# A change to a kernel

A Trainium2 kernel in raw Bass. Each change is traced through the code before it is run; then its result is given, and at the end why.

## The kernel

This version passes the check below.

~~~python
from contextlib import ExitStack
import concourse.bass as bass
from concourse import mybir
F32 = mybir.dt.float32
F32R = mybir.dt.float32r
I32 = mybir.dt.int32
ALU = mybir.AluOpType
ACT = mybir.ActivationFunctionType
AX_X = mybir.AxisListType.X
P = 128
BANK = 512
EPS = 1e-5
DMA_INC = 16
HALF_LOWEST = -3.0e38
class Shapes:
    def __init__(self, x_tiles, ctx_t, w_proj, w_out, mask):
        self.tiles = x_tiles.shape[0]
        self.model_t = x_tiles.shape[2]
        self.model = self.model_t * P
        self.ctx_t = ctx_t.shape[1]
        self.toks = ctx_t.shape[2]
        self.batches, self.keys = mask.shape
        self.heads = w_proj.shape[0]
        self.dim = w_proj.shape[3]
        self.dim_t = self.dim // P
        self.row = self.heads * self.keys
        self.half = self.row // 2
        self.key_t = -(-self.row // P)
        self.per_batch = self.tiles // self.batches
        assert self.toks == self.batches * self.keys and self.half <= BANK and self.heads % 2 == 0
        assert 2 * self.toks <= BANK and self.model <= BANK and self.dim_t == self.model_t == 4
        assert self.batches == 2
    def key_rows(self, j):
        return min(P, self.row - j * P)
def transposes_during(s):
    plan, j = [], 0
    for h in range(s.heads + 1):
        ready = []
        while j < s.key_t and j * P + s.key_rows(j) <= s.keys * h:
            ready += [(j, b) for b in range(s.batches)]
            j += 1
        plan.append(ready)
    return plan
def build(nc, x_tiles, x_rows, ctx_t, wk, wq_t, wv, wo, mask, gamma, beta, out):
    s = Shapes(x_tiles, ctx_t, wk, wo, mask)
    T, H, USES = s.tiles, s.heads, 2 * s.heads
    W_RING, XT_RING, X_RING, XS_RING, OUT_RING = 3, 2, 3, 3, 3
    CHUNK = 2
    CHUNKS = T // CHUNK
    WARM_UP = 8
    plan = transposes_during(s)
    groups = [g for part in plan for g in part]
    group_no = {g: n for n, g in enumerate(groups)}
    with ExitStack() as stack:
        def sb(name, shape, dt=F32):
            return stack.enter_context(nc.sbuf_tensor(name, shape, dt))
        def sem(name):
            return stack.enter_context(nc.semaphore(name))
        ctx_sb = sb("ctx_sb", [P, s.ctx_t, s.toks])
        ctx_split = sb("ctx_split", [P, s.ctx_t, 2 * s.toks], F32R)
        identity = sb("identity", [P, P])
        gamma_sb = sb("gamma_sb", [P, s.model])
        beta_sb = sb("beta_sb", [P, s.model])
        mask_sb = sb("mask_sb", [P, s.toks], I32)
        mask_low = sb("mask_low", [P, s.toks])
        mask_bias = sb("mask_bias", [P, s.batches, s.row])
        minus_half = sb("minus_half", [P, 1])
        zeros = sb("zeros", [P, s.model], mybir.dt.bfloat16)
        with ExitStack() as raw:
            w_proj_sb = [raw.enter_context(nc.sbuf_tensor(f"w_proj{n}", [P, s.ctx_t, s.dim], F32))
                         for n in range(W_RING)]
            w_out_sb = [raw.enter_context(nc.sbuf_tensor(f"w_out{n}", [P, s.dim_t, s.model], F32))
                        for n in range(W_RING)]
        w_proj_lo = [sb(f"w_proj_lo{n}", [P, s.ctx_t, s.dim], F32R) for n in range(W_RING)]
        w_out_lo = [sb(f"w_out_lo{n}", [P, s.dim_t, s.model], F32R) for n in range(W_RING)]
        kv_t = [sb(f"kv_t{n}", [P, s.dim_t, 2 * s.toks], F32R) for n in range(2)]
        rest = [sb(f"rest{n}", [P, 2, s.toks]) for n in range(2)]
        w_out_hi1 = sb("w_out_hi1", [P, s.dim_t, s.model], F32R)
        a_hi = sb("a_hi", [P, s.model_t, s.batches, s.row], F32R)
        a_lo = sb("a_lo", [P, s.model_t, s.batches, s.row], F32R)
        vw_hi = sb("vw_hi", [P, s.batches, s.key_t, s.model], F32R)
        vw_lo = sb("vw_lo", [P, s.batches, s.key_t, s.model], F32R)
        xt_in = [sb(f"xt_in{n}", [P, CHUNK, s.model]) for n in range(XT_RING)]
        with ExitStack() as early:
            w_proj_hi = [early.enter_context(nc.sbuf_tensor(f"w_proj_hi{n}", [P, s.ctx_t, s.dim], F32R))
                         for n in range(2)]
        x_in = [sb(f"x_in{n}", [P, CHUNK, s.model]) for n in range(X_RING)]
        assert X_RING * CHUNK * s.model == 2 * s.ctx_t * s.dim
        xt_hi = [sb(f"xt_hi{n}", [P, s.model_t, P], F32R) for n in range(XS_RING)]
        xt_lo = [sb(f"xt_lo{n}", [P, s.model_t, P], F32R) for n in range(XS_RING)]
        prob1 = sb("prob1", [P, s.row])
        neg_max = [sb(f"neg_max{n}", [P, H]) for n in range(2)]
        sums = [sb(f"sums{n}", [P, H]) for n in range(2)]
        inv_sums = sb("inv_sums", [P, H])
        stats = sb("stats", [P, 6])
        mean_var = [sb(f"mean_var{n}", [P, 2]) for n in range(2)]
        var_eps = sb("var_eps", [P, 1])
        rstd = sb("rstd", [P, 1])
        with nc.sbuf_tensor("w_out_hi0", [P, s.dim_t, s.model], F32R) as w_out_hi0, \
                nc.sbuf_tensor("vw_t", [P, s.model_t, s.batches, s.row], F32) as vw_t:
            w_out_hi = [w_out_hi0, w_out_hi1]
        masked = [sb(f"masked{n}", [P, s.row]) for n in range(2)]
        prob = [sb("prob0", [P, s.row]), prob1]
        assert 3 * s.row <= s.dim_t * s.model
        pt_hi = [sb(f"pt_hi{n}", [P, s.key_t, P], F32R) for n in range(2)]
        pt_lo = [sb(f"pt_lo{n}", [P, s.key_t, P], F32R) for n in range(2)]
        resid = sb("resid", [P, s.model])
        centred = [sb(f"centred{n}", [P, s.model]) for n in range(2)]
        out_sb = [sb(f"out_sb{n}", [P, s.model]) for n in range(OUT_RING)]
        pairs = [stack.enter_context(nc.psum_tensor(f"pair{n}", [P, 2, 512], F32)) for n in range(4)]
        ps_scores = pairs[1::-1]
        ps_pt = pairs[2]
        ps_out = pairs[3]
        ps_proj = pairs[0:2]
        ps_outp = pairs[2:4]
        def ps_vw(h, b):
            return (ps_proj if h < H else ps_outp)[1][:, b, :]
        ld_ctx, ld_mask, ld_gamma, ld_beta = sem("ld_ctx"), sem("ld_mask"), sem("ld_gamma"), sem("ld_beta")
        ld_first = [sem(f"ld_first{n}") for n in range(s.dim_t)]
        ld_second = [sem(f"ld_second{n}") for n in range(2)]
        ld_w_proj = [sem(f"ld_w_proj{n}") for n in range(W_RING)]
        ld_w_out = [sem(f"ld_w_out{n}") for n in range(W_RING)]
        ld_xt = [sem(f"ld_xt{n}") for n in range(XT_RING)]
        ld_x = [sem(f"ld_x{n}") for n in range(X_RING)]
        stored = [sem(f"stored{n}") for n in range(OUT_RING)]
        pe_proj, pe_outp, pe_vw = sem("pe_proj"), sem("pe_outp"), sem("pe_vw")
        pe_scores, pe_pt, pe_out = sem("pe_scores"), sem("pe_pt"), sem("pe_out")
        act_ctx_hi, act_first_hi, act_p_hi, act_o_hi = sem("act_ctx_hi"), sem("act_first_hi"), sem("act_p_hi"), sem("act_o_hi")
        act_kv_hi, act_a_hi, act_vw_t, act_vw_hi = sem("act_kv_hi"), sem("act_a_hi"), sem("act_vw_t"), sem("act_vw_hi")
        act_xt_hi, act_exp, act_pt_hi = sem("act_xt_hi"), sem("act_exp"), sem("act_pt_hi")
        dve_mask, dve_ctx_lo, dve_first_lo, dve_o_lo = sem("dve_mask"), sem("dve_ctx_lo"), sem("dve_first_lo"), sem("dve_o_lo")
        dve_kv_lo, dve_rest = sem("dve_kv_lo"), sem("dve_rest")
        dve_a_lo, dve_vw_t, dve_vw_lo = sem("dve_a_lo"), sem("dve_vw_t"), sem("dve_vw_lo")
        dve_masked, dve_max, dve_inv, dve_prob = sem("dve_masked"), sem("dve_max"), sem("dve_inv"), sem("dve_prob")
        dve_pt_lo, dve_resid, dve_stats, dve_mv = sem("dve_pt_lo"), sem("dve_resid"), sem("dve_stats"), sem("dve_mv")
        dve_centred, dve_zero, dve_last = sem("dve_centred"), sem("dve_zero"), sem("dve_last")
        pool_const, pool_p_lo, pool_xt_lo = sem("pool_const"), sem("pool_p_lo"), sem("pool_xt_lo")
        pool_ve, pool_rstd, pool_scaled, pool_out = sem("pool_ve"), sem("pool_rstd"), sem("pool_scaled"), sem("pool_out")
        def use(n, ring):
            return DMA_INC * (n // ring + 1)
        def first(pair):
            return pair[:, :, 0:s.toks]
        def second(pair):
            return pair[:, :, s.toks:2 * s.toks]
        def by_batch(ap):
            return ap.rearrange("p m (b k) -> p m b k", b=s.batches)
        def head_cols(t, half, h):
            return t[:, 2 * half:2 * half + 2, :, h * s.keys:(h + 1) * s.keys]
        def tile_cols(w, m):
            return w[:, :, m * P:(m + 1) * P]
        def half_cols(w, half):
            return w[:, :, 2 * half * P:2 * (half + 1) * P]
        kv_scale = [float(s.dim) ** -0.5] * H + [1.0] * H
        block = stack.enter_context(nc.Block())
        @block.sync
        def _(sp):
            xt_v = x_tiles.rearrange("t p k q -> p t (k q)")
            x_v = x_rows.rearrange("(t p) n -> p t n", p=P)
            def load_xt(c):
                if c >= XT_RING:
                    sp.wait_ge(act_xt_hi, CHUNK * (c - XT_RING + 1))
                    sp.wait_ge(pool_xt_lo, CHUNK * (c - XT_RING + 1))
                sp.dma_start(xt_in[c % XT_RING][:, :, :], xt_v[:, CHUNK * c:CHUNK * (c + 1), :])\
                  .then_inc(ld_xt[c % XT_RING], DMA_INC)
            def load_x(c):
                if c >= X_RING:
                    sp.wait_ge(dve_resid, CHUNK * (c - X_RING + 1))
                sp.dma_start(x_in[c % X_RING][:, :, :], x_v[:, CHUNK * c:CHUNK * (c + 1), :])\
                  .then_inc(ld_x[c % X_RING], DMA_INC)
            def load_w_proj(u):
                src = (wk, wv)[u // H][u % H]
                if u >= W_RING:
                    sp.wait_ge(pe_proj, 2 * (u - W_RING + 1))
                if u == 0:
                    for m in range(s.dim_t):
                        sp.dma_start(tile_cols(w_proj_sb[0], m), tile_cols(src, m)).then_inc(ld_first[m], DMA_INC)
                elif u == 1:
                    for half in range(2):
                        sp.dma_start(half_cols(w_proj_sb[1], half), half_cols(src, half))\
                          .then_inc(ld_second[half], DMA_INC)
                else:
                    sp.dma_start(w_proj_sb[u % W_RING][:, :, :], src).then_inc(ld_w_proj[u % W_RING], DMA_INC)
            def load_w_out(u):
                src = (wq_t, wo)[u // H][u % H]
                if u >= W_RING:
                    sp.wait_ge(pe_outp, 2 * (u - W_RING + 1))
                sp.dma_start(w_out_sb[u % W_RING][:, :, :], src).then_inc(ld_w_out[u % W_RING], DMA_INC)
            sp.dma_start(ctx_sb[:, :, :], ctx_t).then_inc(ld_ctx, DMA_INC)
            load_w_proj(0)
            for u in range(USES):
                if u + 1 < USES:
                    load_w_proj(u + 1)
                load_w_out(u)
                if u == 1:
                    sp.dma_start(gamma_sb[:, :], gamma.partition_broadcast(P)).then_inc(ld_gamma, DMA_INC)
                    sp.dma_start(beta_sb[:, :], beta.partition_broadcast(P)).then_inc(ld_beta, DMA_INC)
                if H <= u < H + XT_RING:
                    load_xt(u - H)
            sp.wait_ge(pe_proj, 2 * USES)
            for c in range(X_RING):
                load_x(c)
            for i in range(T + OUT_RING):
                if i % CHUNK == 0 and XT_RING + i // CHUNK < CHUNKS:
                    load_xt(XT_RING + i // CHUNK)
                if i % CHUNK == 0 and i >= 2 * CHUNK and X_RING <= i // CHUNK + 1 < CHUNKS:
                    load_x(i // CHUNK + 1)
                t = i - OUT_RING
                if t >= 0:
                    if t < T - 1:
                        sp.wait_ge(pool_out, t + 1)
                    else:
                        sp.wait_ge(dve_last, 1)
                    sp.dma_start(out[t * P:(t + 1) * P, :], out_sb[t % OUT_RING][:, :])\
                      .then_inc(stored[t % OUT_RING], DMA_INC)
            for n in range(OUT_RING):
                sp.wait_ge(stored[n], DMA_INC * len(range(n, T, OUT_RING)))
        @block.tensor
        def _(pe):
            def short_product(pair, bank, w_hi, w_lo, moving, m, tiles):
                cols = slice(m * P, (m + 1) * P)
                steps = [(w, n, k) for k in range(tiles) for w, n in ((w_hi, 2 * s.toks), (w_lo, s.toks))]
                steps[-2:] = steps[:-3:-1]
                for at, (w, n, k) in enumerate(steps):
                    mm = pe.matmul(pair[:, bank, 0:n], w[:, k, cols], moving[:, k, 0:n],
                                   start=(at == 0), stop=(at == len(steps) - 1))
                return mm
            def project(u):
                for m in range(s.dim_t):
                    half = m // 2
                    if u == 0:
                        pe.wait_ge(act_first_hi, m + 1)
                        pe.wait_ge(dve_first_lo, m + 1)
                    elif m % 2 == 0:
                        pe.wait_ge(act_p_hi, 2 * (u - 1) + half + 1)
                        pe.wait_ge(pool_p_lo, 2 * (u - 1) + half + 1)
                        pe.wait_ge(dve_kv_lo, 2 * (u - 1) + half + 1)
                    if m == 2 and u > H + 1:
                        pe.wait_ge(dve_vw_lo, sum(len(part) for part in plan[:u - 1 - H]))
                    mm = short_product(ps_proj[half], m % 2, w_proj_hi[u % 2], w_proj_lo[u % W_RING],
                                       ctx_split, m, s.ctx_t)
                    if m % 2:
                        mm.then_inc(pe_proj, 1)
            def out_product(u):
                pe.wait_ge(dve_kv_lo, 2 * (u + 1))
                for m in range(s.model_t):
                    half = m // 2
                    if m % 2 == 0:
                        pe.wait_ge(act_o_hi, 2 * u + half + 1)
                        pe.wait_ge(dve_o_lo, 2 * u + half + 1)
                        if 0 < u <= H:
                            pe.wait_ge(dve_a_lo, 2 * (u - 1) + half + 1)
                        elif u > H:
                            pe.wait_ge(dve_vw_t, 2 * (u - 1 - H) + half + 1)
                    mm = short_product(ps_outp[half], m % 2, w_out_hi[u % 2], w_out_lo[u % W_RING],
                                       kv_t[u % 2], m, s.dim_t)
                    if m % 2:
                        mm.then_inc(pe_outp, 1)
                    if m == 1 and u >= H:
                        transpose_vw(u - H)
            def transpose_vw(h):
                for j, b in plan[h]:
                    n, rows = group_no[j, b], s.key_rows(j)
                    pe.wait_ge(dve_vw_t, 2 * h)
                    if n >= 2:
                        pe.wait_ge(dve_vw_lo, n - 1)
                    if h < H - 1:
                        pe.wait_ge(dve_kv_lo, 2 * (H + h + 2))
                    elif h == H - 1:
                        pe.wait_ge(dve_masked, 1)
                    for m in range(s.model_t):
                        mm = pe.transpose(ps_vw(h, b)[0:rows, m * P:(m + 1) * P],
                                          vw_t[:, m, b, j * P:j * P + rows], identity[:, :])
                    mm.then_inc(pe_vw, 1)
            def scores(i):
                b = i // s.per_batch
                pe.wait_ge(act_xt_hi, i + 1)
                pe.wait_ge(pool_xt_lo, i + 1)
                if i >= 2:
                    pe.wait_ge(dve_masked, i - 1)
                hi, lo = xt_hi[i % XS_RING], xt_lo[i % XS_RING]
                passes = [(hi, a_hi), (hi, a_lo), (lo, a_hi)]
                for k in range(s.model_t):
                    for n, (xs, a) in enumerate(passes):
                        for half in range(2):
                            mm = pe.matmul(ps_scores[i % 2][:, half, 0:s.half], xs[:, k, :],
                                           a[:, k, b, half * s.half:(half + 1) * s.half],
                                           start=(k == 0 and n == 0),
                                           stop=(k == s.model_t - 1 and n == len(passes) - 1))
                mm.then_inc(pe_scores, 1)
            def transpose_prob(i):
                pe.wait_ge(dve_prob, i + 1)
                if i >= 1:
                    pe.wait_ge(dve_pt_lo, 2 * i)
                for j in range(s.key_t):
                    rows = s.key_rows(j)
                    mm = pe.transpose(ps_pt[0:rows, j // 4, (j % 4) * P:(j % 4 + 1) * P],
                                      prob[i % 2][:, j * P:j * P + rows], identity[:, :])
                mm.then_inc(pe_pt, 1)
            def out_rows(i):
                b = i // s.per_batch
                pe.wait_ge(dve_pt_lo, 2 * (i + 1))
                if i >= 2:
                    pe.wait_ge(dve_resid, i - 1)
                hi, lo = pt_hi[i % 2], pt_lo[i % 2]
                passes = [(hi, vw_hi), (hi, vw_lo), (lo, vw_hi)]
                for j in range(s.key_t):
                    rows = s.key_rows(j)
                    for n, (ps, v) in enumerate(passes):
                        mm = pe.matmul(ps_out[:, i % 2, 0:s.model], ps[0:rows, j, :], v[0:rows, b, j, :],
                                       start=(j == 0 and n == 0),
                                       stop=(j == s.key_t - 1 and n == len(passes) - 1))
                mm.then_inc(pe_out, 1)
            pe.wait_ge(dve_zero, 1)
            for _ in range(WARM_UP):
                pe.matmul(pairs[3][:, 0, 0:s.model], zeros[:, 0:P], zeros[:, :], start=True, stop=True)
            pe.wait_ge(dve_ctx_lo, 1)
            project(0)
            for u in range(USES):
                if u + 1 < USES:
                    project(u + 1)
                if u == USES - 1:
                    pe.wait_ge(dve_a_lo, 2 * H)
                    pe.wait_ge(dve_kv_lo, 2 * USES)
                    scores(0)
                out_product(u)
                if u == H:
                    pe.wait_ge(pool_const, 2)
            scores(1)
            pe.wait_ge(dve_vw_t, 2 * H)
            transpose_vw(H)
            transpose_prob(0)
            for i in range(2, T - 1):
                scores(i)
                if i == 2:
                    pe.wait_ge(dve_vw_lo, len(groups))
                if i < T - 2:
                    out_rows(i - 2)
                    transpose_prob(i - 1)
            scores(T - 1)
            transpose_prob(T - 3)
            out_rows(T - 4)
            transpose_prob(T - 2)
            out_rows(T - 3)
            transpose_prob(T - 1)
            out_rows(T - 2)
            out_rows(T - 1)
        @block.scalar
        def _(act):
            act.dma_start(mask_sb[:, :], mask.rearrange("b k -> (b k)").partition_broadcast(P)).then_inc(ld_mask, DMA_INC)
            def round_first_weights():
                for m in range(s.dim_t):
                    act.wait_ge(ld_first[m], DMA_INC)
                    act.activation(tile_cols(w_proj_hi[0], m), tile_cols(w_proj_sb[0], m), ACT.Copy)\
                       .then_inc(act_first_hi, 1)
            def round_w_proj(u):
                for half in range(2):
                    if u == 1:
                        act.wait_ge(ld_second[half], DMA_INC)
                    elif half == 0:
                        act.wait_ge(ld_w_proj[u % W_RING], use(u - (W_RING if u % W_RING < 2 else 0), W_RING))
                    if u >= 2 and half == 0:
                        act.wait_ge(pe_proj, 2 * (u - 1))
                    act.activation(half_cols(w_proj_hi[u % 2], half), half_cols(w_proj_sb[u % W_RING], half),
                                   ACT.Copy).then_inc(act_p_hi, 1)
            def round_w_out(u):
                act.wait_ge(ld_w_out[u % W_RING], use(u, W_RING))
                if u >= 2:
                    act.wait_ge(pe_outp, 2 * (u - 1))
                for half in range(2):
                    act.activation(half_cols(w_out_hi[u % 2], half), half_cols(w_out_sb[u % W_RING], half),
                                   ACT.Copy).then_inc(act_o_hi, 1)
            def round_kv(u):
                if u >= 2:
                    act.wait_ge(pe_outp, 2 * (u - 1))
                for half in range(2):
                    act.wait_ge(pe_proj, 2 * u + half + 1)
                    act.activation(kv_t[u % 2][:, 2 * half:2 * half + 2, 0:s.toks], first(ps_proj[half]),
                                   ACT.Copy, scale=kv_scale[u]).then_inc(act_kv_hi, 1)
            def take_out_product(u, half):
                act.wait_ge(pe_outp, 2 * u + half + 1)
                to, done = (a_hi, act_a_hi) if u < H else (vw_t, act_vw_t)
                act.activation(head_cols(to, half, u % H), by_batch(first(ps_outp[half])), ACT.Copy).then_inc(done, 1)
            def split_vw(h):
                for j, b in plan[h]:
                    rows = s.key_rows(j)
                    act.wait_ge(pe_vw, group_no[j, b] + 1)
                    act.activation(vw_hi[0:rows, b, j, :], ps_vw(h, b)[0:rows, 0:s.model], ACT.Copy)\
                       .then_inc(act_vw_hi, 1)
            def split_xt(i):
                c = i // CHUNK
                act.wait_ge(ld_xt[c % XT_RING], use(c, XT_RING))
                if i >= XS_RING:
                    act.wait_ge(pe_scores, i - XS_RING + 1)
                act.activation(xt_hi[i % XS_RING][:, :, :],
                               xt_in[c % XT_RING][:, i % CHUNK, :].rearrange("p (k q) -> p k q", q=P),
                               ACT.Copy).then_inc(act_xt_hi, 1)
            def exps(i):
                act.wait_ge(dve_max, i + 1)
                for h in range(H):
                    cols = slice(h * s.keys, (h + 1) * s.keys)
                    e = act.activation(prob[i % 2][:, cols], masked[i % 2][:, cols], ACT.Exp,
                                       bias=neg_max[i % 2][:, h:h + 1], accum_out=sums[i % 2][:, h:h + 1])
                e.then_inc(act_exp, 1)
            def split_pt(i):
                act.wait_ge(pe_pt, i + 1)
                if i >= 2:
                    act.wait_ge(pe_out, i - 1)
                full = s.row // P
                act.activation(pt_hi[i % 2][:, 0:full, :],
                               ps_pt[:, 0, :].rearrange("p (j q) -> p j q", q=P), ACT.Copy).then_inc(act_pt_hi, 1)
                act.activation(pt_hi[i % 2][0:s.row % P, full, :], ps_pt[0:s.row % P, 1, 0:P],
                               ACT.Copy).then_inc(act_pt_hi, 1)
            early_xt = [u for u in range(H + 1, USES) if not plan[u - H]][:XS_RING]
            assert len(early_xt) == XS_RING
            act.wait_ge(ld_ctx, DMA_INC)
            act.activation(ctx_split[:, :, 0:s.toks], ctx_sb[:, :, :], ACT.Copy).then_inc(act_ctx_hi, 1)
            round_first_weights()
            round_w_proj(1)
            round_kv(0)
            round_w_out(0)
            for u in range(USES):
                if u + 1 < USES:
                    round_kv(u + 1)
                if u + 2 < USES:
                    round_w_proj(u + 2)
                if u == USES - 1:
                    exps(0)
                take_out_product(u, 0)
                if u >= H:
                    split_vw(u - H)
                if u + 1 < USES:
                    round_w_out(u + 1)
                take_out_product(u, 1)
                if u in early_xt:
                    split_xt(early_xt.index(u))
            split_vw(H)
            split_xt(3)
            split_pt(0)
            exps(1)
            for i in range(2, T):
                if i + 2 < T:
                    split_xt(i + 2)
                exps(i)
                split_pt(i - 1)
            split_pt(T - 1)
        @block.vector
        def _(dve):
            dve.memset(zeros[:, :], 0.0).then_inc(dve_zero, 1)
            dve.wait_ge(act_ctx_hi, 1)
            dve.tensor_tensor(ctx_split[:, :, s.toks:2 * s.toks], ctx_sb[:, :, :],
                              ctx_split[:, :, 0:s.toks].bitcast(F32), ALU.subtract).then_inc(dve_ctx_lo, 1)
            for m in range(s.dim_t):
                dve.wait_ge(act_first_hi, m + 1)
                dve.tensor_tensor(tile_cols(w_proj_lo[0], m), tile_cols(w_proj_sb[0], m),
                                  tile_cols(w_proj_hi[0], m).bitcast(F32), ALU.subtract).then_inc(dve_first_lo, 1)
            dve.wait_ge(ld_mask, DMA_INC)
            dve.tensor_scalar(mask_low[:, :], mask_sb[:, :], 0.0, HALF_LOWEST, ALU.is_equal, ALU.mult)\
               .then_inc(dve_mask, 1)
            dve.wait_ge(dve_mask, 1)
            low = mask_low[:, :].rearrange("p (b k) -> p b k", b=s.batches).unsqueeze(2)\
                .to_broadcast([P, s.batches, H, s.keys])
            dve.tensor_tensor(mask_bias[:, :, :].rearrange("p b (h k) -> p b h k", h=H), low, low, ALU.add)\
               .then_inc(dve_mask, 1)
            def split_w_out(u):
                for half in range(2):
                    dve.wait_ge(act_o_hi, 2 * u + half + 1)
                    dve.tensor_tensor(half_cols(w_out_lo[u % W_RING], half), half_cols(w_out_sb[u % W_RING], half),
                                      half_cols(w_out_hi[u % 2], half).bitcast(F32), ALU.subtract)\
                       .then_inc(dve_o_lo, 1)
            rests = [0]
            def next_rest():
                rests[0] += 1
                return rest[rests[0] % 2]
            def split_kv(u):
                for half in range(2):
                    tiles = kv_t[u % 2][:, 2 * half:2 * half + 2, :]
                    r = next_rest()
                    dve.wait_ge(act_kv_hi, 2 * u + half + 1)
                    dve.scalar_tensor_tensor(out=r[:, :, :], in0=first(ps_proj[half]), scalar=kv_scale[u],
                                             in1=tiles[:, :, 0:s.toks].bitcast(F32), op0=ALU.mult,
                                             op1=ALU.subtract).then_inc(dve_rest, 1)
                    dve.wait_ge(dve_rest, rests[0])
                    dve.scalar_tensor_tensor(out=tiles[:, :, s.toks:2 * s.toks], in0=second(ps_proj[half]),
                                             scalar=kv_scale[u], in1=r[:, :, :], op0=ALU.mult, op1=ALU.add)\
                       .then_inc(dve_kv_lo, 1)
            def take_out_product(u, half):
                pair = ps_outp[half]
                if u < H:
                    r = by_batch(next_rest()[:, :, :])
                    dve.wait_ge(act_a_hi, 2 * u + half + 1)
                    dve.tensor_tensor(r, by_batch(first(pair)), head_cols(a_hi, half, u).bitcast(F32), ALU.subtract)\
                       .then_inc(dve_rest, 1)
                    dve.wait_ge(dve_rest, rests[0])
                    dve.tensor_tensor(head_cols(a_lo, half, u), by_batch(second(pair)), r, ALU.add)\
                       .then_inc(dve_a_lo, 1)
                else:
                    sum_to = head_cols(vw_t, half, u - H)
                    dve.wait_ge(act_vw_t, 2 * (u - H) + half + 1)
                    dve.tensor_tensor(sum_to, by_batch(second(pair)), sum_to, ALU.add).then_inc(dve_vw_t, 1)
            def split_vw(h):
                for j, b in plan[h]:
                    rows = s.key_rows(j)
                    dve.wait_ge(act_vw_hi, group_no[j, b] + 1)
                    dve.tensor_tensor(vw_lo[0:rows, b, j, :], ps_vw(h, b)[0:rows, 0:s.model],
                                      vw_hi[0:rows, b, j, :].bitcast(F32), ALU.subtract).then_inc(dve_vw_lo, 1)
            def mask_and_max(i):
                b = i // s.per_batch
                dve.wait_ge(pe_scores, i + 1)
                if i >= 2:
                    dve.wait_ge(act_exp, i - 1)
                dve.tensor_tensor(masked[i % 2][:, :].rearrange("p (a k) -> p a k", a=2), ps_scores[i % 2][:, :, 0:s.half],
                                  mask_bias[:, b, :].rearrange("p (a k) -> p a k", a=2), ALU.add)\
                   .then_inc(dve_masked, 1)
                dve.wait_ge(dve_masked, i + 1)
                dve.tensor_reduce(neg_max[i % 2][:, :], masked[i % 2][:, :].rearrange("p (h k) -> p h k", h=H), AX_X,
                                  ALU.max, negate=True).then_inc(dve_max, 1)
            def normalise(i):
                dve.wait_ge(act_exp, i + 1)
                dve.wait_ge(dve_prob, i)
                dve.reciprocal(inv_sums[:, :], sums[i % 2][:, :]).then_inc(dve_inv, 1)
                dve.wait_ge(dve_inv, i + 1)
                by_head = prob[i % 2][:, :].rearrange("p (h k) -> p h k", h=H)
                dve.tensor_tensor(by_head, by_head, inv_sums[:, :].unsqueeze(2).to_broadcast([P, H, s.keys]),
                                  ALU.mult).then_inc(dve_prob, 1)
            def split_pt(i):
                full = s.row // P
                dve.wait_ge(act_pt_hi, 2 * i + 1)
                dve.tensor_tensor(pt_lo[i % 2][:, 0:full, :], ps_pt[:, 0, :].rearrange("p (j q) -> p j q", q=P),
                                  pt_hi[i % 2][:, 0:full, :].bitcast(F32), ALU.subtract).then_inc(dve_pt_lo, 1)
                dve.wait_ge(act_pt_hi, 2 * i + 2)
                dve.tensor_tensor(pt_lo[i % 2][0:s.row % P, full, :], ps_pt[0:s.row % P, 1, 0:P],
                                  pt_hi[i % 2][0:s.row % P, full, :].bitcast(F32), ALU.subtract)\
                   .then_inc(dve_pt_lo, 1)
            def residual(i):
                c = i // CHUNK
                dve.wait_ge(pe_out, i + 1)
                dve.wait_ge(ld_x[c % X_RING], use(c, X_RING))
                dve.wait_ge(dve_centred, i)
                if i == 0:
                    dve.wait_ge(ld_gamma, DMA_INC)
                y = resid[:, :]
                dve.tensor_tensor(y, ps_out[:, i % 2, 0:s.model], x_in[c % X_RING][:, i % CHUNK, :], ALU.add)\
                   .then_inc(dve_resid, 1)
                dve.wait_ge(dve_resid, i + 1)
                dve.bn_stats(stats[:, :], y).then_inc(dve_stats, 1)
                dve.wait_ge(dve_stats, i + 1)
                if i >= 2:
                    dve.wait_ge(pool_out, i - 1)
                mv = mean_var[i % 2]
                dve.bn_aggr(mv[:, :], stats[:, :]).then_inc(dve_mv, 1)
                dve.wait_ge(dve_mv, i + 1)
                dve.scalar_tensor_tensor(out=centred[i % 2][:, :], in0=y, scalar=mv[:, 0:1], in1=gamma_sb[:, :],
                                         op0=ALU.subtract, op1=ALU.mult).then_inc(dve_centred, 1)
            split_kv(0)
            split_w_out(0)
            for u in range(USES):
                if u + 1 < USES:
                    split_kv(u + 1)
                if u == USES - 1:
                    mask_and_max(0)
                take_out_product(u, 0)
                if u >= H:
                    split_vw(u - H)
                if u + 1 < USES:
                    split_w_out(u + 1)
                take_out_product(u, 1)
            normalise(0)
            mask_and_max(1)
            split_vw(H)
            split_pt(0)
            mask_and_max(2)
            normalise(1)
            split_pt(1)
            normalise(2)
            for i in range(3, T - 1):
                mask_and_max(i)
                residual(i - 3)
                if i == T - 2:
                    mask_and_max(T - 1)
                normalise(i)
                split_pt(i - 1)
            normalise(T - 1)
            split_pt(T - 2)
            residual(T - 4)
            split_pt(T - 1)
            residual(T - 3)
            residual(T - 2)
            residual(T - 1)
            dve.wait_ge(pool_rstd, T)
            dve.wait_ge(dve_centred, T)
            last = (T - 1) % OUT_RING
            dve.wait_ge(stored[last], DMA_INC * ((T - 1) // OUT_RING))
            dve.scalar_tensor_tensor(out=out_sb[last][:, :], in0=centred[(T - 1) % 2][:, :], scalar=rstd[:, 0:1],
                                     in1=beta_sb[:, :], op0=ALU.mult, op1=ALU.add).then_inc(dve_last, 1)
        @block.gpsimd
        def _(pool):
            pool.memset(minus_half[:, :], -0.5)
            pool.memset(identity[:, :], 0.0).then_inc(pool_const, 1)
            pool.wait_ge(pool_const, 1)
            pool.affine_select(out=identity[:, :], in_=identity[:, :], compare_op=ALU.not_equal, fill=1.0, base=0,
                               pattern=[[-1, P]], channel_multiplier=1).then_inc(pool_const, 1)
            pool.wait_ge(pool_const, 2)
            def split_xt(i):
                c = i // CHUNK
                pool.wait_ge(act_xt_hi, i + 1)
                src = xt_in[c % XT_RING][:, i % CHUNK, :].rearrange("p (k q) -> p k q", q=P)
                pool.tensor_tensor(xt_lo[i % XS_RING][:, :, :], src, xt_hi[i % XS_RING][:, :, :].bitcast(F32),
                                   ALU.subtract).then_inc(pool_xt_lo, 1)
            def scale_and_shift(i):
                c, o = centred[i % 2][:, :], out_sb[i % OUT_RING][:, :]
                pool.wait_ge(dve_mv, i + 1)
                pool.tensor_scalar(var_eps[:, :], mean_var[i % 2][:, 1:2], EPS, None, ALU.add).then_inc(pool_ve, 1)
                pool.wait_ge(pool_ve, i + 1)
                pool.tensor_tensor(rstd[:, :], var_eps[:, :], minus_half[:, :], ALU.pow).then_inc(pool_rstd, 1)
                if i == T - 1:
                    return
                pool.wait_ge(pool_rstd, i + 1)
                pool.wait_ge(dve_centred, i + 1)
                pool.tensor_scalar(c, c, rstd[:, 0:1], 1.0, ALU.mult, ALU.mult).then_inc(pool_scaled, 1)
                if i >= OUT_RING:
                    pool.wait_ge(stored[i % OUT_RING], DMA_INC * (i // OUT_RING))
                pool.wait_ge(pool_scaled, i + 1)
                pool.tensor_tensor(o, c, beta_sb[:, :], ALU.add).then_inc(pool_out, 1)
            for u in range(1, USES):
                for half in range(2):
                    pool.wait_ge(act_p_hi, 2 * (u - 1) + half + 1)
                    pool.tensor_tensor(half_cols(w_proj_lo[u % W_RING], half), half_cols(w_proj_sb[u % W_RING], half),
                                       half_cols(w_proj_hi[u % 2], half).bitcast(F32), ALU.subtract)\
                        .then_inc(pool_p_lo, 1)
            pool.wait_ge(ld_beta, DMA_INC)
            split_xt(0)
            split_xt(1)
            split_xt(2)
            for i in range(1, T + 3):
                if i + 2 < T:
                    split_xt(i + 2)
                if i >= 3:
                    scale_and_shift(i - 3)
def kernel(x, ctx_768, mask_BxS2_if1, L0_xattn_Wq, L0_xattn_Wk, L0_xattn_Wv, L0_xattn_Wo, L0_xattn_gamma,
           L0_xattn_beta):
    import numpy as np
    import concourse.bacc as bacc
    from concourse.bass_utils import run_bass_kernel_spmd
    batches, queries, model = x.shape
    _, keys, ctx_width = ctx_768.shape
    dim = 512
    heads = L0_xattn_Wk.shape[1] // dim
    x, ctx = np.asarray(x), np.asarray(ctx_768)
    def by_partition(w):
        w = np.asarray(w)
        return w.reshape(w.shape[0] // P, P, heads, dim).transpose(2, 1, 0, 3)
    def tall(w):
        w = np.asarray(w)
        return w.reshape(heads, dim // P, P, w.shape[1]).transpose(0, 2, 1, 3)
    arrays = {
        "x_tiles": x.reshape(batches * queries // P, P, model // P, P).transpose(0, 3, 2, 1),
        "x_rows": x.reshape(batches * queries, model),
        "ctx_t": ctx.reshape(batches * keys, ctx_width // P, P).transpose(2, 1, 0),
        "wk": by_partition(L0_xattn_Wk),
        "wq_t": tall(np.asarray(L0_xattn_Wq).T),
        "wv": by_partition(L0_xattn_Wv),
        "wo": tall(L0_xattn_Wo),
        "mask": np.asarray(mask_BxS2_if1),
        "gamma": np.asarray(L0_xattn_gamma),
        "beta": np.asarray(L0_xattn_beta),
    }
    arrays = {name: np.ascontiguousarray(a) for name, a in arrays.items()}
    nc = bacc.Bacc("TRN2", target_bir_lowering=False, num_devices=1, dynamic_dma_scratch_size=1024)
    aps = {n: nc.dram_tensor(n, a.shape, mybir.dt.from_np(a.dtype), kind="ExternalInput").ap()
           for n, a in arrays.items()}
    out = nc.dram_tensor("out", (batches * queries, model), F32, kind="ExternalOutput").ap()
    build(nc, out=out, **aps)
    result = run_bass_kernel_spmd(nc, [arrays], core_ids=[0])
    return result.results[0]["out"].reshape(batches, queries, model)
~~~

## The check

Each version is built for the chip and then run in the instruction-level simulator with its race detector on. The run must end, and the outputs must be finite and agree with the reference within bounds. A version can fail by a data race, a semaphore race, a deadlock, NaN or inf, wrong values, a read of memory that it has not written, or a refusal by the build. The simulator fills memory that was never written with NaN and refuses most reads of bytes that still belong to an earlier tile.

## Change 1, to the kernel above

~~~diff
--- before.py
+++ after.py
@@ -12,6 +12,7 @@
 EPS = 1e-5
 DMA_INC = 16
 HALF_LOWEST = -3.0e38
+PAD_FROM = 96
 class Shapes:
     def __init__(self, x_tiles, ctx_t, w_proj, w_out, mask):
         self.tiles = x_tiles.shape[0]
@@ -110,6 +111,8 @@
         pairs = [stack.enter_context(nc.psum_tensor(f"pair{n}", [P, 2, 512], F32)) for n in range(4)]
         ps_scores = pairs[1::-1]
         ps_pt = pairs[2]
+        pt_blocks = ps_pt[:, :, :].rearrange("p a n -> p (a n)")[:, 0:s.key_t * P]\
+            .rearrange("p (j q) -> p j q", q=P)
         ps_out = pairs[3]
         ps_proj = pairs[0:2]
         ps_outp = pairs[2:4]
@@ -134,7 +137,7 @@
         dve_masked, dve_max, dve_inv, dve_prob = sem("dve_masked"), sem("dve_max"), sem("dve_inv"), sem("dve_prob")
         dve_pt_lo, dve_resid, dve_stats, dve_mv = sem("dve_pt_lo"), sem("dve_resid"), sem("dve_stats"), sem("dve_mv")
         dve_centred, dve_zero, dve_last = sem("dve_centred"), sem("dve_zero"), sem("dve_last")
-        pool_const, pool_p_lo, pool_xt_lo = sem("pool_const"), sem("pool_p_lo"), sem("pool_xt_lo")
+        pool_pad, pool_const, pool_p_lo, pool_xt_lo = sem("pool_pad"), sem("pool_const"), sem("pool_p_lo"), sem("pool_xt_lo")
         pool_ve, pool_rstd, pool_scaled, pool_out = sem("pool_ve"), sem("pool_rstd"), sem("pool_scaled"), sem("pool_out")
         def use(n, ring):
             return DMA_INC * (n // ring + 1)
@@ -290,7 +293,7 @@
             def transpose_prob(i):
                 pe.wait_ge(dve_prob, i + 1)
                 if i >= 1:
-                    pe.wait_ge(dve_pt_lo, 2 * i)
+                    pe.wait_ge(dve_pt_lo, i)
                 for j in range(s.key_t):
                     rows = s.key_rows(j)
                     mm = pe.transpose(ps_pt[0:rows, j // 4, (j % 4) * P:(j % 4 + 1) * P],
@@ -298,15 +301,14 @@
                 mm.then_inc(pe_pt, 1)
             def out_rows(i):
                 b = i // s.per_batch
-                pe.wait_ge(dve_pt_lo, 2 * (i + 1))
+                pe.wait_ge(dve_pt_lo, i + 1)
                 if i >= 2:
                     pe.wait_ge(dve_resid, i - 1)
                 hi, lo = pt_hi[i % 2], pt_lo[i % 2]
                 passes = [(hi, vw_hi), (hi, vw_lo), (lo, vw_hi)]
                 for j in range(s.key_t):
-                    rows = s.key_rows(j)
                     for n, (ps, v) in enumerate(passes):
-                        mm = pe.matmul(ps_out[:, i % 2, 0:s.model], ps[0:rows, j, :], v[0:rows, b, j, :],
+                        mm = pe.matmul(ps_out[:, i % 2, 0:s.model], ps[:, j, :], v[:, b, j, :],
                                        start=(j == 0 and n == 0),
                                        stop=(j == s.key_t - 1 and n == len(passes) - 1))
                 mm.then_inc(pe_out, 1)
@@ -384,6 +386,8 @@
                 for j, b in plan[h]:
                     rows = s.key_rows(j)
                     act.wait_ge(pe_vw, group_no[j, b] + 1)
+                    if rows < P:
+                        act.wait_ge(pool_pad, 2 * s.batches)
                     act.activation(vw_hi[0:rows, b, j, :], ps_vw(h, b)[0:rows, 0:s.model], ACT.Copy)\
                        .then_inc(act_vw_hi, 1)
             def split_xt(i):
@@ -405,11 +409,7 @@
                 act.wait_ge(pe_pt, i + 1)
                 if i >= 2:
                     act.wait_ge(pe_out, i - 1)
-                full = s.row // P
-                act.activation(pt_hi[i % 2][:, 0:full, :],
-                               ps_pt[:, 0, :].rearrange("p (j q) -> p j q", q=P), ACT.Copy).then_inc(act_pt_hi, 1)
-                act.activation(pt_hi[i % 2][0:s.row % P, full, :], ps_pt[0:s.row % P, 1, 0:P],
-                               ACT.Copy).then_inc(act_pt_hi, 1)
+                act.activation(pt_hi[i % 2][:, :, :], pt_blocks, ACT.Copy).then_inc(act_pt_hi, 1)
             early_xt = [u for u in range(H + 1, USES) if not plan[u - H]][:XS_RING]
             assert len(early_xt) == XS_RING
             act.wait_ge(ld_ctx, DMA_INC)
@@ -501,6 +501,8 @@
                 for j, b in plan[h]:
                     rows = s.key_rows(j)
                     dve.wait_ge(act_vw_hi, group_no[j, b] + 1)
+                    if rows < P:
+                        dve.wait_ge(pool_pad, 2 * s.batches)
                     dve.tensor_tensor(vw_lo[0:rows, b, j, :], ps_vw(h, b)[0:rows, 0:s.model],
                                       vw_hi[0:rows, b, j, :].bitcast(F32), ALU.subtract).then_inc(dve_vw_lo, 1)
             def mask_and_max(i):
@@ -523,14 +525,9 @@
                 dve.tensor_tensor(by_head, by_head, inv_sums[:, :].unsqueeze(2).to_broadcast([P, H, s.keys]),
                                   ALU.mult).then_inc(dve_prob, 1)
             def split_pt(i):
-                full = s.row // P
-                dve.wait_ge(act_pt_hi, 2 * i + 1)
-                dve.tensor_tensor(pt_lo[i % 2][:, 0:full, :], ps_pt[:, 0, :].rearrange("p (j q) -> p j q", q=P),
-                                  pt_hi[i % 2][:, 0:full, :].bitcast(F32), ALU.subtract).then_inc(dve_pt_lo, 1)
-                dve.wait_ge(act_pt_hi, 2 * i + 2)
-                dve.tensor_tensor(pt_lo[i % 2][0:s.row % P, full, :], ps_pt[0:s.row % P, 1, 0:P],
-                                  pt_hi[i % 2][0:s.row % P, full, :].bitcast(F32), ALU.subtract)\
-                   .then_inc(dve_pt_lo, 1)
+                dve.wait_ge(act_pt_hi, i + 1)
+                dve.tensor_tensor(pt_lo[i % 2][:, :, :], pt_blocks, pt_hi[i % 2][:, :, :].bitcast(F32),
+                                  ALU.subtract).then_inc(dve_pt_lo, 1)
             def residual(i):
                 c = i // CHUNK
                 dve.wait_ge(pe_out, i + 1)
@@ -594,6 +591,10 @@
                                      in1=beta_sb[:, :], op0=ALU.mult, op1=ALU.add).then_inc(dve_last, 1)
         @block.gpsimd
         def _(pool):
+            last = s.key_t - 1
+            for v in (vw_hi, vw_lo):
+                for b in range(s.batches):
+                    pool.memset(v[PAD_FROM:P, b, last, :].bitcast(F32), 0.0).then_inc(pool_pad, 1)
             pool.memset(minus_half[:, :], -0.5)
             pool.memset(identity[:, :], 0.0).then_inc(pool_const, 1)
             pool.wait_ge(pool_const, 1)
~~~

### Trace

1. The hunks in order.
- `PAD_FROM = 96`, a new constant.
- `pt_blocks`: a view of `ps_pt` (= `pairs[2]`), flattened to 1024 columns, cut to `key_t * P`, shape [128, key_t, 128].
- New semaphore `pool_pad`.
- `transpose_prob` waits `dve_pt_lo >= i` instead of `2 * i`.
- `out_rows` waits `dve_pt_lo >= i + 1`; its matmuls read all 128 partitions of `pt_*` and `vw_*`.
- ACT `split_vw` waits `pool_pad >= 4` when `rows < P`.
- ACT `split_pt`: one copy of `pt_blocks`, one increment of `act_pt_hi`.
- DVE `split_vw`: the same `pool_pad` wait.
- DVE `split_pt`: one subtraction, waits `act_pt_hi >= i + 1`, one increment of `dve_pt_lo`.
- Pool: four memsets of `v[96:128, b, last, :].bitcast(F32)` on `vw_hi` and `vw_lo`, each adding 1 to `pool_pad`.

2. Shapes. The input sizes are not printed. The old code reads all of bank 0 as `full` blocks of 128, so `full = 4` and `key_t = 5`, with 512 < row < 640. `assert X_RING * CHUNK * s.model == 2 * s.ctx_t * s.dim` gives 3·2·512 = 2·6·512. The `early_xt` assert needs three empty plan entries among h = 1..H−1. With H = 8 and keys = 77, row is 616 and the plan is: block 0 at h=2 (154), block 1 at h=4 (308), block 2 at h=5 (385), block 3 at h=7 (539), block 4 at h=8. The empty entries are h = 1, 3, 6, which fits. The last block then has 104 rows, and 96 is the quadrant start below it. These numbers are inferred from the asserts and are used below.

3. Semaphore counts. `act_pt_hi` and `dve_pt_lo` now rise once per tile. DVE tile 0 waits 1, tile 5 waits 6, tile T−1 waits T. `transpose_prob(1)` waits `dve_pt_lo >= 1`, the end of the DVE read of tile 0, which itself followed the ACT read, so both readers of `pairs[2]` are done before it is overwritten. `out_rows(T - 1)` waits T, the final count. No other line uses these two semaphores. Each has a single incrementing engine, so every wait value matches one instruction.

4. Bank conflict between ACT and DVE on `ps_pt`? DVE starts only after `dve.wait_ge(act_pt_hi, i + 1)`, that is after the whole copy. ACT's next copy waits `pe_pt >= i + 2`, which follows `dve_pt_lo >= i + 1`. The three engines take turns. The slot `pt_lo[i % 2]` is guarded through `act.wait_ge(pe_out, i - 1)`, which the change keeps.

5. The view `pt_blocks`. Block j lies at flat columns 128j..128j+127. The transposes write `ps_pt[0:rows, j // 4, (j % 4) * P:...]`, so j = 4 is bank 1, columns 0..127, flat 512..639. The mapping agrees. The row of `pair2` is 1024 fp32 per partition, so the pattern stays inside the tensor's row. The Trainium skill, Advanced Engine Details and Errata, states that trn2 lets one instruction read several PSUM banks. The DVE subtraction has one PSUM input. This operand is legal.

6. New read: partitions 104..127 of bank 1, columns 0..127. The transpose of block 4 writes only partitions 0..103. Who wrote the rest? `ps_outp = pairs[2:4]`, and `out_product` with m = 1 writes `ps_outp[0][:, 1, 0:n]` with n = 2·154 = 308 on all 128 partitions, under the same tensor `pair2`. The last such write is in `out_product(15)`, before `transpose_prob(0)` on PE. The bytes are written and finite, the stale VW product. DVE's last use of that bank in `take_out_product` is behind `pe.wait_ge(dve_vw_t, 2 * H)`. No unwritten read arises, and `pt_hi`, `pt_lo` are now written on all partitions.

7. Values. The stale rows of `pt_hi` and `pt_lo` meet rows 104..127 of `vw_hi` and `vw_lo`, block 4. Those are zero from the memsets, and finite times zero adds nothing. Rows 96..103 are zeroed first and then overwritten by `split_vw(H)`. Blocks 0..3 have 128 rows as before.

8. Order of the memsets. Four increments, all from Pool, and the waits are for the full 2·2 = 4, so any completion order satisfies them correctly. ACT and DVE both wait before writing `[0:104, b, 4, :]`. PE reads after `pe.wait_ge(dve_vw_lo, len(groups))`, which follows the DVE wait on `pool_pad`. The memsets wait on nothing, so they cannot join a cycle. They touch disjoint bytes from each other and from `minus_half` and `identity`.

9. Do `vw_hi` and `vw_lo` alias anything live at kernel start? The `raw` scope frees six buffers: 3·12288 + 3·8192 = 61440 bytes. `w_proj_lo` and `w_out_lo`, allocated next, take 3·12288 + 3·8192 = 61440 bytes, an exact cover. `vw_hi` and `vw_lo` come later, on `stack`, and before the `early` scope. They own their bytes, and the early memsets hit no weight.

10. Legality of the memset operand. GpSimd writes SBUF, start partition 96, 32 partitions, 4-byte elements, aligned: all allowed. The dtype is the open point. `vw_hi` and `vw_lo` are `F32R` and are consumed by matmuls as float32r. In the passing kernel every engine write into an `F32R` tensor has an `F32R` output pattern (`act.activation(vw_hi[...])`, `dve.tensor_tensor(vw_lo[...])`, `pool.tensor_tensor(xt_lo[...])`), and `.bitcast(F32)` appears only on inputs. The change adds the first write through an F32 view into bytes that a float32r matmul reads, since `v[:, b, j, :]` now covers partitions 104..127. The hi/lo split exists because a write to float32r rounds; a memset with F32 output is not such a rounding write, although 0.0 is exact in both. The Trainium skill, DMA: Bandwidth & Descriptors, states that a float32r destination always counts as a cast, even from a float32r source, so the build treats the two types as distinct on the write side. Whether the build refuses a float32r matmul operand produced by an F32 write, the Trainium skill does not say.

11. Against that, one printed fact: the weight DMAs write `w_proj_sb` as F32 into bytes later read as `w_proj_lo`, but under another tensor name and overwritten by an `F32R` write before the matmul. That case differs from step 10, where the F32 write is the last writer of the bytes read, so it neither closes nor confirms the point.

12. Weighing. Counts, ordering, aliasing and values all close on printed lines. The riskiest new data access is the read of `pair2` bank 1, partitions 104..127, closed by the full-partition write `pair[:, bank, 0:n]` in `out_product`, with the zero pad ordered by `dve.wait_ge(pool_pad, 2 * s.batches)` and `dve_vw_lo`. The one point left open is a build refusal of the F32-view memset in step 10, which no printed line or stated rule establishes. The forecast from the printed lines is a pass, with that refusal as the main risk.

Verdict before the run: it passes the check (chance of passing: 57 in 100).

### Result

The version failed with a data race.

~~~text
RaceCondition: Serialization hazard (Pool instruction with Q7 core 0 writing SBUF partitions 96-111 then Pool instruction with Q7 core 6 writing SBUF partitions 96-111): the earlier instruction is Pool instruction #8 and engine Pool is only synchronized with Pool instructions through #4 when the current instruction issues; two Q7 cores both reading, or both writing, the same 16 SBUF partitions at the same time can corrupt data and hang the Pool engine (seen on trn2 hardware). Make the Pool engine wait for the earlier instruction's completion before it issues the current one.
Earlier instruction:
I-4921 :  PL Memset out=[dt.float32@vw_lo_set+496128:[[5120, 32], [1, 512]]] mode=Const constant=0  update:S[pool_pad]++1
Current instruction:
I-4922 :  PL Memset out=[dt.float32@minus_half_set:[[1, 128], [1, 1]]] mode=Const constant=3204448256 
~~~

## Trying a fix

The message pairs two consecutive Pool memsets. The earlier, Pool instruction #8, is I-4921, the last pad memset, on `vw_lo`; the current, I-4922, fills `minus_half`. Q7 cores count from the operand's start partition. With `PAD_FROM = 96`, core 0 writes 96-111 and core 1 writes 112-127; `minus_half` starts at partition 0, so cores 6 and 7 write those ranges. Disjoint bytes do not help: the hazard is two cores on the same 16 partitions, and Pool was synchronized only through #4. The added loop put the shifted memsets there without a wait. The repair makes Pool wait for all 2 x 2 = 4 increments of `pool_pad` before `minus_half`. One wait suffices: the four pad memsets share one mapping, and later printed Pool compute instructions start at partition 0.

~~~diff
--- before.py
+++ after.py
@@ -596,4 +596,5 @@
                 for b in range(s.batches):
                     pool.memset(v[PAD_FROM:P, b, last, :].bitcast(F32), 0.0).then_inc(pool_pad, 1)
+            pool.wait_ge(pool_pad, 2 * s.batches)
             pool.memset(minus_half[:, :], -0.5)
             pool.memset(identity[:, :], 0.0).then_inc(pool_const, 1)
~~~

The wait counts all four pad memsets, so Pool is synchronized through #8 before the core mapping changes. Those memsets precede the wait and wait on nothing, so the count of 4 is reached and no cycle forms. The consumers' waits stay as they were. What remains is a fault hidden behind the first: the read of stale `pair2` rows 104-127, or the F32 pad inside a float32r operand. Both look sound, so a pass is likely. Chance of passing: 88 in 100.

The patched version passed the check.

The pass confirms that one Pool wait closes the hazard and that neither the stale `pair2` rows nor the F32 pad fails the check; the patched version was not run on a chip. The patch cures the fault and keeps the whole change. It gives up the overlap of `minus_half` with the pad memsets. The printed code shows no second place to mend.

## Why change 1 failed

The deciding rule comes from the simulator's message: the same 16 partitions must not be written, or read, by two Q7 cores at once, whatever the bytes. The Trainium skill, GPSIMD Engine Reference, agrees that consecutive Pool instructions are no barrier between cores. Before the change, `minus_half` and `identity` also ran without a wait between them, but both start at partition 0, so each partition kept its core.

The trace in hindsight. Step 8 went wrong: "They touch disjoint bytes from each other and from `minus_half` and `identity`." That is true of the bytes, but the step took it as enough and did not ask which Q7 core serves which partitions. Step 10 noted "start partition 96, 32 partitions" and closed with "all allowed", checking only the operand.

The printed code showed the sign: every other Pool compute instruction covers partitions 0 to 127, the four new ones alone start at 96, and no `pool.wait_ge(pool_pad, ...)` stands before `pool.memset(minus_half[:, :], -0.5)`. The skill's warning about cores running ahead was not consulted.

The main risk of steps 10 and 12, a refusal of the F32-view write, was no fault: the patched version keeps `.bitcast(F32)` in `pool.memset` and passes. Step 12 repeated the error of step 8 with "Counts, ordering, aliasing and values all close on printed lines": the order between the last pad memset and `minus_half` was open.

The counts of step 3 and the plan of step 2 hold on a recount, and the offset in the message, 496128 = 96·5120 + 2560 + 4·512, confirms `key_t` = 5. Step 2 has one false equation: 3·2·512 is 3072 and 2·6·512 is 6144, so the assert gives `ctx_t` = 3. Step 9 carries that slip: 12288 should be 6144 and both sums 43008. The cover is still exact, and the slip has no part in the failure.

To carry over. When a change adds a GpSimd compute instruction, compare its start partition and its partition range with those of the Pool instructions before and after it. Where two of them start at different partitions, and different Q7 cores would both write, or both read, the same 16 partitions, check that Pool waits for the earlier one's completion before it issues the later one. Disjoint bytes do not close that check.
